# Redistribution of the node-block pipeline over the l0, l1a and l1b edge stages

A Trainium2 kernel in raw Bass, reviewed for correctness before it was run.

## The reference

~~~python
import numpy as np
import jax
import jax.numpy as jnp
def _softmax(x, axis=-1):
    return jax.nn.softmax(x, axis=axis)
def _gelu(x):
    return jax.nn.gelu(x, approximate=True)
def _silu(x):
    return jax.nn.silu(x)
def _sigmoid(x):
    return jax.nn.sigmoid(x)
def _layernorm(x, axis=-1, eps=1e-05):
    m = jnp.mean(x, axis=axis, keepdims=True)
    v = jnp.var(x, axis=axis, keepdims=True)
    return (x - m) / jnp.sqrt(v + eps)
def _scatter_add(tgt, idx, src, axis=0):
    return tgt.at[idx].add(src)
def _segment_sum(src, seg, n):
    return jax.ops.segment_sum(src, seg, n)
kernel_name = 'mk_gnn_resnorm_d4_gnn_r64_c64728'
def setup_inputs(seed: int=0):
    np.random.seed(seed)
    _w = jnp.asarray
    def _rec_inputs():
        import jax
        import jax.numpy as jnp
        _gk = jax.random.key(seed)
        x = -0.000202 + 1 * jax.random.normal(jax.random.fold_in(_gk, 1), (100000, 64), jnp.float32)
        src = jax.random.randint(jax.random.fold_in(_gk, 2), (25000,), 0, 100000, jnp.int32)
        dst = jnp.minimum((100000 * jax.random.uniform(jax.random.fold_in(_gk, 3), (25000,)) ** 2.0).astype(jnp.int32), 99999)
        _o = jnp.argsort(dst, stable=True)
        src = src[_o]
        dst = dst[_o]
        edge_attr_32 = -9.77346e-05 + 0.999888 * jax.random.normal(jax.random.fold_in(_gk, 12), (25000, 32), jnp.float32)
        edge_attr_8 = 0.000254156 + 0.999948 * jax.random.normal(jax.random.fold_in(_gk, 13), (25000, 8), jnp.float32)
        edge_type_16 = jax.random.randint(jax.random.fold_in(_gk, 15), (25000,), 0, 16, jnp.int32)
        edge_weight1 = jax.random.uniform(jax.random.fold_in(_gk, 16), (25000, 1), jnp.float32, 0.0, 0.999999)
        return (x, src, dst, edge_attr_32, edge_attr_8, edge_type_16, edge_weight1)
    x, src, dst, edge_attr_32, edge_attr_8, edge_type_16, edge_weight1 = _rec_inputs()
    def _L0_gnn_setup():
        import jax, jax.numpy as jnp
        import numpy as np
        N = 100000
        E = 25000
        IN = 64
        OUT = 64
        ED = 8
        H1 = OUT
        H2 = OUT // 2
        NEG_SLOPE = 0.01
        key = jax.random.key(seed)
        ks = jax.random.split(key, 16)
        s = 0.05
        x = jax.random.normal(ks[0], (N, IN), dtype=jnp.float32)
        edge_index = jax.random.randint(ks[1], (2, E), 0, N, dtype=jnp.int64)
        edge_attr = jax.random.normal(ks[2], (E, ED), dtype=jnp.float32)
        W_src = jax.random.normal(ks[3], (OUT, IN), dtype=jnp.float32) * s
        b_src = jnp.zeros((OUT,), jnp.float32)
        W_tgt = jax.random.normal(ks[4], (OUT, IN), dtype=jnp.float32) * s
        b_tgt = jnp.zeros((OUT,), jnp.float32)
        W_edge = jax.random.normal(ks[5], (OUT, ED), dtype=jnp.float32) * s
        b_edge = jnp.zeros((OUT,), jnp.float32)
        W1 = jax.random.normal(ks[6], (H1, 3 * OUT), dtype=jnp.float32) * s
        b1 = jnp.zeros((H1,), jnp.float32)
        W2 = jax.random.normal(ks[7], (H2, H1), dtype=jnp.float32) * s
        b2 = jnp.zeros((H2,), jnp.float32)
        W3 = jax.random.normal(ks[8], (1, H2), dtype=jnp.float32) * s
        b3 = jnp.zeros((1,), jnp.float32)
        return dict(x=x, edge_index=edge_index, edge_attr=edge_attr, W_src=W_src, b_src=b_src, W_tgt=W_tgt, b_tgt=b_tgt, W_edge=W_edge, b_edge=b_edge, W1=W1, b1=b1, W2=W2, b2=b2, W3=W3, b3=b3)
    _L0_gnn_all = _L0_gnn_setup()
    _L0_gnn_in = {k: v for k, v in _L0_gnn_all.items() if k in ('W_src', 'b_src', 'W_tgt', 'b_tgt', 'W_edge', 'b_edge', 'W1', 'b1', 'W2', 'b2', 'W3', 'b3')}
    del _L0_gnn_all
    def _L1_gnn_setup():
        import jax, jax.numpy as jnp
        import numpy as np
        N_NODES = 100000
        N_EDGES = 25000
        IN_FEAT = 64
        OUT_FEAT = 64
        key = jax.random.key(seed)
        ks = jax.random.split(key, 8)
        feature = jax.random.normal(ks[0], (N_NODES, IN_FEAT), dtype=jnp.float32)
        src = jax.random.randint(ks[1], (N_EDGES,), 0, N_NODES, dtype=jnp.int32)
        dst = jax.random.randint(ks[2], (N_EDGES,), 0, N_NODES, dtype=jnp.int32)
        W_out = jax.random.normal(ks[3], (IN_FEAT, OUT_FEAT), dtype=jnp.float32) / np.sqrt(IN_FEAT)
        b_out = jax.random.normal(ks[4], (OUT_FEAT,), dtype=jnp.float32) / np.sqrt(IN_FEAT)
        attn_w = jax.random.normal(ks[5], (2 * OUT_FEAT,), dtype=jnp.float32) / np.sqrt(2 * OUT_FEAT)
        res_W = jax.random.normal(ks[6], (IN_FEAT, OUT_FEAT), dtype=jnp.float32) / np.sqrt(IN_FEAT)
        res_b = jax.random.normal(ks[7], (OUT_FEAT,), dtype=jnp.float32) / np.sqrt(IN_FEAT)
        return {'feature': feature, 'src': src, 'dst': dst, 'W_out': W_out, 'b_out': b_out, 'attn_w': attn_w, 'res_W': res_W, 'res_b': res_b}
    _L1_gnn_all = _L1_gnn_setup()
    _L1_gnn_in = {k: v for k, v in _L1_gnn_all.items() if k in ('W_out', 'b_out', 'attn_w', 'res_W', 'res_b')}
    del _L1_gnn_all
    def _L2_gnn_setup():
        import jax, jax.numpy as jnp
        import numpy as np
        N_NODES = 100000
        N_EDGES = 25000
        NODE_IN = 64
        EDGE_DIM = 32
        NODE_OUT = 64
        key = jax.random.key(seed)
        ks = jax.random.split(key, 8)
        return {'nfeats': jax.random.normal(ks[0], (N_NODES, NODE_IN), dtype=jnp.float32), 'efeats': jax.random.normal(ks[1], (N_EDGES, EDGE_DIM), dtype=jnp.float32), 'src': jax.random.randint(ks[2], (N_EDGES,), 0, N_NODES, dtype=jnp.int32), 'dst': jax.random.randint(ks[3], (N_EDGES,), 0, N_NODES, dtype=jnp.int32), 'W_msg_w': jax.random.normal(ks[4], (NODE_IN + EDGE_DIM, NODE_OUT), dtype=jnp.float32) * 0.1, 'W_msg_b': jax.random.normal(ks[5], (NODE_OUT,), dtype=jnp.float32) * 0.1, 'W_apply_w': jax.random.normal(ks[6], (NODE_IN + NODE_OUT, NODE_OUT), dtype=jnp.float32) * 0.1, 'W_apply_b': jax.random.normal(ks[7], (NODE_OUT,), dtype=jnp.float32) * 0.1}
    _L2_gnn_all = _L2_gnn_setup()
    _L2_gnn_in = {k: v for k, v in _L2_gnn_all.items() if k in ('W_msg_w', 'W_msg_b', 'W_apply_w', 'W_apply_b')}
    del _L2_gnn_all
    def _L3_gnn_setup():
        import jax, jax.numpy as jnp
        import numpy as np
        N_NODES = 50000
        N_EDGES = 25000
        REL_NUM = 16
        D_IN = 64
        D_OUT = 64
        key = jax.random.key(seed)
        k_h, k_w, k_n, k_s, k_d, k_r = jax.random.split(key, 6)
        h = jax.random.normal(k_h, (N_NODES, D_IN), dtype=jnp.float32)
        limit = float(np.sqrt(6.0 / (D_IN + D_OUT)))
        weight = jax.random.uniform(k_w, (REL_NUM, D_IN, D_OUT), dtype=jnp.float32, minval=-limit, maxval=limit)
        norm = jax.random.uniform(k_n, (N_EDGES, 1), dtype=jnp.float32)
        src = jax.random.randint(k_s, (N_EDGES,), 0, N_NODES)
        dst = jax.random.randint(k_d, (N_EDGES,), 0, N_NODES)
        rel_type = jax.random.randint(k_r, (N_EDGES,), 0, REL_NUM)
        return {'h': h, 'weight': weight, 'norm': norm, 'src': src, 'dst': dst, 'rel_type': rel_type}
    _L3_gnn_all = _L3_gnn_setup()
    _L3_gnn_in = {k: v for k, v in _L3_gnn_all.items() if k in ('weight',)}
    del _L3_gnn_all
    return {'x': x, 'src': src, 'dst': dst, 'edge_attr_32': edge_attr_32, 'edge_attr_8': edge_attr_8, 'edge_type_16': edge_type_16, 'edge_weight1': edge_weight1, 'L0_gnn_W_src': _L0_gnn_in['W_src'], 'L0_gnn_b_src': _L0_gnn_in['b_src'], 'L0_gnn_W_tgt': _L0_gnn_in['W_tgt'], 'L0_gnn_b_tgt': _L0_gnn_in['b_tgt'], 'L0_gnn_W_edge': _L0_gnn_in['W_edge'], 'L0_gnn_b_edge': _L0_gnn_in['b_edge'], 'L0_gnn_W1': _L0_gnn_in['W1'], 'L0_gnn_b1': _L0_gnn_in['b1'], 'L0_gnn_W2': _L0_gnn_in['W2'], 'L0_gnn_b2': _L0_gnn_in['b2'], 'L0_gnn_W3': _L0_gnn_in['W3'], 'L0_gnn_b3': _L0_gnn_in['b3'], 'L1_gnn_W_out': _L1_gnn_in['W_out'], 'L1_gnn_b_out': _L1_gnn_in['b_out'], 'L1_gnn_attn_w': _L1_gnn_in['attn_w'], 'L1_gnn_res_W': _L1_gnn_in['res_W'], 'L1_gnn_res_b': _L1_gnn_in['res_b'], 'L2_gnn_W_msg_w': _L2_gnn_in['W_msg_w'], 'L2_gnn_W_msg_b': _L2_gnn_in['W_msg_b'], 'L2_gnn_W_apply_w': _L2_gnn_in['W_apply_w'], 'L2_gnn_W_apply_b': _L2_gnn_in['W_apply_b'], 'L3_gnn_weight': _L3_gnn_in['weight']}
def reference(x, src, dst, edge_attr_32, edge_attr_8, edge_type_16, edge_weight1, L0_gnn_W_src, L0_gnn_b_src, L0_gnn_W_tgt, L0_gnn_b_tgt, L0_gnn_W_edge, L0_gnn_b_edge, L0_gnn_W1, L0_gnn_b1, L0_gnn_W2, L0_gnn_b2, L0_gnn_W3, L0_gnn_b3, L1_gnn_W_out, L1_gnn_b_out, L1_gnn_attn_w, L1_gnn_res_W, L1_gnn_res_b, L2_gnn_W_msg_w, L2_gnn_W_msg_b, L2_gnn_W_apply_w, L2_gnn_W_apply_b, L3_gnn_weight):
    import jax
    import jax.numpy as jnp
    def _L0_gnn_ref(x, edge_index, edge_attr, W_src, b_src, W_tgt, b_tgt, W_edge, b_edge, W1, b1, W2, b2, W3, b3):
        import jax, jax.numpy as jnp
        import numpy as np
        N = 100000
        E = 25000
        IN = 64
        OUT = 64
        ED = 8
        H1 = OUT
        H2 = OUT // 2
        NEG_SLOPE = 0.01
        src, tgt = (edge_index[0], edge_index[1])
        x_source = x @ W_src.T + b_src
        x_target = x @ W_tgt.T + b_tgt
        edge_trans = edge_attr @ W_edge.T + b_edge
        combined = jnp.concatenate([x_source[src], x_target[tgt], edge_trans], axis=1)
        h = jax.nn.leaky_relu(combined @ W1.T + b1, NEG_SLOPE)
        h = jax.nn.leaky_relu(h @ W2.T + b2, NEG_SLOPE)
        e = (h @ W3.T + b3)[:, 0]
        e = jax.nn.relu(e)
        msg = e[:, None] * x_source[src]
        out = jax.ops.segment_sum(msg, tgt, num_segments=x.shape[0])
        return out + x_target
    def _L1_gnn_ref(feature, src, dst, W_out, b_out, attn_w, res_W, res_b):
        import jax, jax.numpy as jnp
        import numpy as np
        N_NODES = 100000
        N_EDGES = 25000
        IN_FEAT = 64
        OUT_FEAT = 64
        n = feature.shape[0]
        z = feature @ W_out + b_out
        d = z.shape[1]
        s_src = z @ attn_w[:d]
        s_dst = z @ attn_w[d:]
        e = jax.nn.gelu(s_src[src] + s_dst[dst], approximate=False)
        m = jax.ops.segment_max(e, dst, num_segments=n)
        m = jnp.where(jnp.isfinite(m), m, 0.0)
        ex = jnp.exp(e - m[dst])
        denom = jax.ops.segment_sum(ex, dst, num_segments=n)
        a = ex / jnp.maximum(denom[dst], 1e-20)
        h = jax.ops.segment_sum(a[:, None] * z[src], dst, num_segments=n)
        h = h + (feature @ res_W + res_b)
        return h
    def _L2_gnn_ref(nfeats, efeats, src, dst, W_msg_w, W_msg_b, W_apply_w, W_apply_b):
        import jax, jax.numpy as jnp
        import numpy as np
        N_NODES = 100000
        N_EDGES = 25000
        NODE_IN = 64
        EDGE_DIM = 32
        NODE_OUT = 64
        n_nodes = nfeats.shape[0]
        m = jnp.concatenate([nfeats[src], efeats], axis=-1) @ W_msg_w + W_msg_b
        s = jax.ops.segment_sum(m, dst, num_segments=n_nodes)
        cnt = jax.ops.segment_sum(jnp.ones((m.shape[0],), m.dtype), dst, num_segments=n_nodes)
        h_neigh = s / jnp.maximum(cnt, 1.0)[:, None]
        h = jnp.concatenate([nfeats, h_neigh], axis=-1) @ W_apply_w + W_apply_b
        return jax.nn.relu(h)
    def _L3_gnn_ref(h, weight, norm, src, dst, rel_type):
        import jax, jax.numpy as jnp
        import numpy as np
        N_NODES = 50000
        N_EDGES = 25000
        REL_NUM = 16
        D_IN = 64
        D_OUT = 64
        n_nodes = h.shape[0]
        transformed = jnp.einsum('nd,rdo->nro', h, weight)
        msg = transformed[src, rel_type] * norm
        agg = jax.ops.segment_sum(msg, dst, num_segments=n_nodes)
        return jax.nn.relu(agg)
    edge_index = jnp.stack([src, dst])
    x = _layernorm(x + _L0_gnn_ref(x, edge_index, edge_attr_8, L0_gnn_W_src, L0_gnn_b_src, L0_gnn_W_tgt, L0_gnn_b_tgt, L0_gnn_W_edge, L0_gnn_b_edge, L0_gnn_W1, L0_gnn_b1, L0_gnn_W2, L0_gnn_b2, L0_gnn_W3, L0_gnn_b3), axis=-1)
    x = _layernorm(x + _L1_gnn_ref(x, src, dst, L1_gnn_W_out, L1_gnn_b_out, L1_gnn_attn_w, L1_gnn_res_W, L1_gnn_res_b), axis=-1)
    x = _layernorm(x + _L2_gnn_ref(x, edge_attr_32, src, dst, L2_gnn_W_msg_w, L2_gnn_W_msg_b, L2_gnn_W_apply_w, L2_gnn_W_apply_b), axis=-1)
    x = _layernorm(x + _L3_gnn_ref(x, L3_gnn_weight, edge_weight1, src, dst, edge_type_16), axis=-1)
    return x
_drawn_inputs = setup_inputs
def setup_inputs(seed=0):
    import zlib
    import numpy as np
    out = dict(_drawn_inputs(seed))
    spreads = {'L0_gnn_b_src': (0.0, 0.8),
     'L0_gnn_b_tgt': (0.0, 0.1),
     'L0_gnn_b_edge': (0.0, 0.8),
     'L0_gnn_b1': (0.0, 0.8),
     'L0_gnn_b2': (0.0, 2.0)}
    factors = {'edge_attr_8': 8.0,
     'L0_gnn_W_src': 8.0,
     'L0_gnn_W_edge': 8.0,
     'L0_gnn_W1': 8.0,
     'L0_gnn_W2': 8.0,
     'L0_gnn_W3': 8.0,
     'L2_gnn_W_msg_b': 2.725}
    for name, (base, spread) in spreads.items():
        noise = np.random.default_rng([zlib.crc32(name.encode()), seed]).standard_normal(out[name].shape)
        drawn = base * np.exp(spread * noise) if base else spread * noise
        out[name] = jnp.asarray(drawn.astype(out[name].dtype))
    for name, factor in factors.items():
        out[name] = (out[name] * factor).astype(out[name].dtype)
    return out
~~~

## The kernel before

This version passed the check below.

Parts that the change does not touch are left out, as marked.

~~~python
from contextlib import ExitStack
import concourse.bass as bass
from concourse import mybir
F32 = mybir.dt.float32
BF16 = mybir.dt.bfloat16
I32 = mybir.dt.int32
ALU = mybir.AluOpType
ACT = mybir.ActivationFunctionType
AX = mybir.AxisListType
N, E, F, P = 100000, 25000, 64, 128
REL = 16
CW = 512
CH = -(-E // (2 * CW))
SLOTS = CH * 2 * CW
TILES = SLOTS // P
TPC = TILES // CH
RP = TILES // 2
NB = 4 * CH
NPAD = NB * 2 * CW
EPS = 1e-5
SLOPE = 0.01
NO_ROW = 1 << 20
NEG = -1.0e30
assert NPAD >= N and CH % 2 == 1
NODES = {"l0": (0, 27), "l1a": (27, 62), "l1b": (62, NB + 3)}
COLUMN = [n % 4 * 2 + n // 4 for n in range(TPC)]
LAST_TILES = [s for n, s in enumerate(COLUMN) if (CH - 1) * 2 * CW + n * P < E]
LOOK = [(0, 1, 2), (3, 4, 5), (6, 7)]
PIECES = ["eye", "cen", "w_src", "w_tgt", "w_srcT", "w1aT", "w1bT", "w1cT", "w2T", "w3rep",
          "res_wT", "w_outT", "w_tgtI", "attn_rep", "msg1", "app1", "app2", "w_edge", "msg2"]
COLS = ["b_src", "b_tgt", "b_edge", "b1", "b2", "b3", "res_b", "b_out", "msg_b", "app_b",
        "attn1_0", "attn1_1", "attn2_0", "attn2_1"]
ROWS = 16 * TPC
LN = {f"{what}{who}": 1 for what in ("sq", "ss", "sd", "rs") for who in "DS"}
BOTH = {"scan": 2, "carry": 2, "msg": 1, "cD": 1, "cS": 1, "D": 1, "S": 1, **LN}
STAGES = ["l0", "l1a", "l1b", "l2", "l3"]
COUNT = {
    "l0": {"rows": ROWS, "rowsD": ROWS, "turn": 1, "T": 1, "TD": 1, "D0": 1, "attr": 16, "stream": 32,
           "near": 16 * len(LOOK), "step": len(LOOK), "row": len(LOOK), "match": TPC, "look": len(LOOK),
           "xsT": 1, "z1": 1, "z1b": 1, "h1": 1, "z2": 1, "z2b": 1, "h2": 1, "e": 1, "eg": 1, "xs": 1, "T2": 1, "DT": 1, "tab": 16,
           **BOTH},
    "l1a": {"rows": ROWS, "turn": 1, "T": 1, "ST": 1, "s": 1, "sc": 1},
    "l1b": {"stream": 64, "T2": 1, "DT": 1, "tab": 16, **BOTH},
    "l2": {"rows": ROWS, "turn": 1, "T": 1, "attr": 16, "stream": 32, "inv": 32, "xsT": 1, "yS": 1, "rS": 1, "m": 1,
           "addS": 1, "yD": 1, "rD": 1, "tab": 16, **BOTH},
    "l3": {"rows": ROWS, "turn": 2, "T": 2, "rel": 32, "stream": 32, "xw": 1, "xAB": 2, "mask": REL, "pair": REL // 2,
           "rD": 1, "scan": 2, "carry": 2, "cD": 1, "addD": 1, "D": 1, "sqD": 1, "ssD": 1, "sdD": 1, "rsD": 1,
           "out": ROWS},
    "a": {"in": 16, "stored": 16, **{w: 1 for w in (
        "c0", "c1", "c2", "T1", "T2", "x1T", "x2T", "y", "r", "sq0", "sq1", "sq2", "ss0", "ss1", "ss2", "sd0", "sd1",
        "sd2", "rs0", "rs1", "rs2", "x1", "x2", "c2s", "out")}},
}
RINGS = {"rows": 4, "rowsD": 4, "attr": 2, "stream": 2, "inv": 2, "rel": 2, "tab": 2, "out": 2, "in": 2, "stored": 2}
def chunk(c):
    return 0 <= c < CH
def block(i):
    return 0 <= i < NB
def nodes(stage, t, steps):
    lo, hi = NODES[stage]
    return range(lo + (hi - lo) * t // steps, lo + (hi - lo) * (t + 1) // steps)
def build(nc, x, xT, dst_col, nxt_col, src_col, src_run, dst_run, base_col, place, attr8T, attr32T,
          rel_flat, weight_col, wpack, cpack, relpack, out):
    with ExitStack() as ctx:
        def sb(name, shape, dt=F32):
            return ctx.enter_context(nc.sbuf_tensor(name, shape, dt))
        sems = {}
        def sem(name):
            if name not in sems:
                sems[name] = ctx.enter_context(nc.semaphore(name))
            return sems[name]
        def ring_of(stage, what):
            return 1 if stage == "a" and what == "out" else RINGS.get(what, 1)
        def signal(name, c):
            stage, _, what = name.partition("_")
            ring = ring_of(stage, what)
            own = f"a_{what}" if stage == "a" else what
            assert what in COUNT[stage], name
            return sem(own if ring == 1 else f"{own}{c % ring}")
        def done(name, c, part=None):
            if c < 0 or part == 0 and c == 0:
                return sem("consts"), 1
            stage, _, what = name.partition("_")
            ring, per = ring_of(stage, what), COUNT[stage][what]
            earlier = STAGES[:STAGES.index(stage)] if stage in STAGES else []
            before = sum(COUNT[s].get(what, 0) * len(range(c % ring, CH, ring)) for s in earlier)
            return signal(name, c), before + per * (c // ring) + (per if part is None else part)
        dtab = [nc.dram_tensor(f"dtab{l}", (SLOTS, F), F32, kind="Internal").ap() for l in (1, 2, 3)]
        keep_flat = nc.dram_tensor("keep_flat", (SLOTS,), F32, kind="Internal").ap()
        inv_flat = nc.dram_tensor("inv_flat", (SLOTS,), F32, kind="Internal").ap()
        attn_flat = nc.dram_tensor("attn_flat", (SLOTS,), F32, kind="Internal").ap()
        S = sb("S", [P, CH * CW])
        D = sb("D", [P, CH * CW])
        dstc = sb("dstc", [P, TILES], I32)
        srcc = sb("srcc", [P, TILES], I32)
        nxtc = sb("nxtc", [P, TILES], I32)
        qcol = sb("qcol", [P, TILES], I32)
        outc = sb("outc", [P, TILES], I32)
        wcol = sb("wcol", [P, TILES])
        key = sb("key", [P, TILES])
        spot = sb("spot", [P, TILES])
        sc = sb("sc", [P, 2, TILES])
        stream = sb("stream", [P, 2, 2, CW])
        attr = sb("attr", [F, 2, CW])
        w = sb("w", [P, len(PIECES), P])
        cols = sb("cols", [P, len(COLS)])
        relw = sb("relw", [P, REL // 2, F])
        relid = sb("relid", [P, REL // 2])
        folded = sb("folded", [P, 5, P])
        edge1 = sb("edge1", [16, P])
        attn_w = sb("attn_w", [P, 4])
        fcol = sb("fcol", [P, 3])
        ones_b = sb("ones_b", [P, P], BF16)
        one = sb("one", [1, 1])
        epsc = sb("epsc", [P, 2])
        brow = sb("brow", [P, 3, CW], BF16)
        NT = sb("NT", [P, 13, CW])
        EB = sb("EB", [P, 12, CW])
        small = sb("small", [P, 2, 3, 8])
        asmall = sb("asmall", [P, 3, 3, 8])
        token = sb("token", [1, 4])
        carry = sb("carry", [P, 1])
        runs = sb("runs", [RP, 4, 2, P])
        rowbuf = sb("rowbuf", [1, 4, TILES + 2])
        ends = sb("ends", [RP, 4, 2])
        first = sb("first", [RP, 2])
        table = sb("table", [RP, 2, P + 1])
        base = sb("base", [RP, 2])
        placec = sb("placec", [P, P])
        near = sb("near", [RP, 3, 3 * P], I32)
        step = sb("step", [RP, 2, 2, 3 * P])
        bank = [ctx.enter_context(nc.psum_tensor(f"bank{i}", [P, CW], F32)) for i in range(8)]
        def W(name, k=P, m=P):
            return w[0:k, PIECES.index(name), 0:m]
        def col(name, m=P):
            return cols[0:m, COLS.index(name):COLS.index(name) + 1]
        A1, B1, M0, M1, WOC = (folded[:, i, :] for i in range(5))
        eye = W("eye")
        cen = W("cen")
        def rows64(t):
            return t.rearrange("p (s f) -> p s f", f=F)
        def bcast8(t):
            return t.rearrange("p (s o) -> p s o", o=1).broadcast_to([P, 8, F])
        def cs(c):
            return bass.ds(c * CW, CW)
        def tc(c):
            return bass.ds(c * TPC, TPC)
        def quarter(t, j):
            return t[:, j * P:(j + 1) * P]
        def chunk_rows(t, c, s):
            return t[:, c * CW + s * F:c * CW + (s + 1) * F]
        def half_row(flat, c, h):
            return flat[bass.ds(c * 2 * CW + h * CW, CW)].rearrange("(o n) -> o n", o=1).broadcast_to([F, CW])
        node_in = [NT[:, 0, :], NT[:, 1, :]]
        node_sq = [NT[:, 2, :], NT[:, 3, :], NT[:, 4, :]]
        node_x1, node_x1T = NT[:, 5, :], NT[:, 6, :]
        node_x2, node_x2T = [NT[:, 7, :], NT[:, 8, :]], NT[:, 9, :]
        node_r, node_out = NT[:, 10, :], [NT[:, 11, :], NT[:, 12, :]]
        xsT, h1, h2 = [EB[:, i, :] for i in (0, 1)], EB[:, 2, :], EB[:, 3, :]
        eg, msg = EB[:, 4, :], EB[:, 5, :]
        agg = EB[:, 6, :]
        sqD, sqS = EB[:, 7, :], EB[:, 8, :]
        dn = [EB[:, 9, :], EB[:, 10, :]]
        junk = EB[:, 11, :]
        msg2, agg2 = [EB[:, 5, :], EB[:, 2, :]], [EB[:, 6, :], EB[:, 3, :]]
        rS, rD, cadd = EB[:, 2, :], EB[:, 3, :], EB[:, 11, :]
        xAB = [EB[:, 2, :], EB[:, 3, :]]
        xw2 = NT[:, 11:13, :].rearrange("p a n -> p (a n)")
        relB = [NT[:, 8, :], NT[:, 9, :]]
        rL = NT[:, 10, :]
        def rt(i):
            return EB[0:RP, i, 0:2 * P].rearrange("p (g n) -> p g n", g=2)
        block_ = ctx.enter_context(nc.Block())
        @block_.sync
        def _(sp):
            sp.dma_start(dstc[:, :], dst_col).then_inc(sem("dstc_in"), 16)
            sp.dma_start(srcc[:, :], src_col).then_inc(sem("srcc_in"), 16)
            sp.dma_start(w[:, :, :], wpack.rearrange("p (n m) -> p n m", m=P)).then_inc(sem("weights_in"), 16)
            sp.dma_start(cols[:, :], cpack).then_inc(sem("weights_in"), 16)
            sp.dma_start(relw[:, :, :], relpack[:, 0:REL // 2 * F].rearrange("p (k m) -> p k m", m=F)
                         ).then_inc(sem("weights_in"), 16)
            sp.dma_start(relid[:, :], relpack[:, REL // 2 * F:]).then_inc(sem("weights_in"), 16)
            for i, at in enumerate((P, P + 1, P + 2, 1, 2)):
                sp.dma_start(rt(7 + i).bitcast(I32),
                             dst_run[at:at + SLOTS].rearrange("(g p n) -> p g n", g=2, n=P)
                             ).then_inc(sem("runs_in"), 16)
            sp.dma_start(base[:, :], base_col).then_inc(sem("runs_in"), 16)
            sp.dma_start(placec[:, :], place.rearrange("(o n) -> o n", o=1).broadcast_to([P, P])
                         ).then_inc(sem("runs_in"), 16)
            sp.dma_start(nxtc[:, :], nxt_col).then_inc(sem("index_in"), 16)
            sp.dma_start(wcol[:, :], weight_col).then_inc(sem("index_in"), 16)
            def node_load(i):
                if block(i):
                    sp.wait_ge(*done("a_c0", i - 2))
                    sp.dma_start(node_in[i % 2], xT[:, cs(i)]).then_inc(signal("a_in", i), 16)
            def node_store(i):
                if block(i):
                    sp.wait_ge(*done("a_out", i))
                    sp.dma_start(out[bass.ds(i * 1024, 1024), :].rearrange("(p s) f -> p (s f)", p=P),
                                 node_out[i % 2]).then_inc(signal("a_stored", i), 16)
            def node_io(i):
                node_load(i + 1)
                node_store(i - 3)
            def attr_in(c):
                if chunk(c):
                    sp.wait_ge(*done("l0_z1", c - 2))
                    sp.dma_start(attr[0:16, c % 2, :], attr8T[:, cs(c)]).then_inc(signal("l0_attr", c), 16)
            def near_in(c, g):
                if chunk(c):
                    sp.wait_ge(*done("l0_step", c - 1, g + 1))
                    n = len(LOOK[g]) * P
                    sp.dma_start(near[:, g, 0:n],
                                 src_run[bass.ds(c * 2 * CW + LOOK[g][0] * P, n)].rearrange("(o n) -> o n", o=1)
                                 .broadcast_to([RP, n])).then_inc(signal("l0_near", c), 16)
            def keep_in(stage, c):
                if chunk(c):
                    sp.wait_ge(*done(f"{stage}_scan", c - 2))
                    for h in range(2):
                        sp.dma_start(stream[h * F:(h + 1) * F, 0, c % 2, :], half_row(keep_flat, c, h)
                                     ).then_inc(signal(f"{stage}_stream", c), 16)
            node_load(0)
            attr_in(0)
            for g in range(len(LOOK)):
                near_in(0, g)
            sp.wait_ge(sem("keep_run"), 1)
            sp.dma_start(keep_flat.rearrange("(g p n) -> p g n", g=2, n=P), runs[:, 0, :, :]
                         ).then_inc(sem("flat_out"), 16)
            sp.wait_ge(sem("flat_out"), 16)
            keep_in("l0", 0)
            for t in range(CH + 2):
                for i in nodes("l0", t, CH + 2):
                    node_load(i + 1)
                attr_in(t + 1)
                near_in(t + 1, 0)
                near_in(t + 1, 1)
                for i in nodes("l0", t, CH + 2):
                    node_store(i - 3)
                near_in(t + 1, 2)
                keep_in("l0", t + 1)
            for t in range(CH + 1):
                for i in nodes("l1a", t, CH + 1):
                    node_io(i)
            sp.wait_ge(sem("inv_run"), 1)
# ... lines 243 to 256 left out
            for t in range(-1, CH + 1):
                attn_in(t + 1)
                keep_in("l1b", t + 1)
                if t >= 0:
                    for i in nodes("l1b", t, CH + 1):
                        node_io(i)
            def inv_in(c):
# ... lines 264 to 282 left out
            sp.wait_ge(*done("l2_scan", CH - 1))
            sp.wait_ge(*done("a_x2T", NB - 1))
            for c in range(CH):
                rel_in(c)
                keep_in("l3", c)
            for i in (NB - 2, NB - 1):
                sp.wait_ge(*done("a_stored", i))
            for c in (CH - 2, CH - 1):
                sp.wait_ge(*done("l3_out", c))
        @block_.gpsimd
        def _(pool):
# ... lines 294 to 336 left out
            pool.wait_ge(*done("l0_look", CH - 1))
            for c in layer("l1a", "l0", 1, qcol):
                pass
            def node_scale(i):
# ... lines 341 to 347 left out
            for t in range(CH + 1):
                if chunk(t):
                    pool.wait_ge(*done("l1b_stream", t))
                    pool.wait_ge(*done("l1b_scan", t - 2))
                    pool.tensor_tensor(msg2[t % 2], S[:, cs(t)], stream[:, 1, t % 2, :], ALU.mult
                                       ).then_inc(signal("l1b_msg", t), 1)
                for i in nodes("l1b", t, CH + 1):
                    node_scale(i)
            for c in layer("l2", "l1b", 2, qcol):
                pass
            def final_scatter(c):
                pool.wait_ge(*done("l3_D", c))
                carry_waits()
                for s in tiles_of(c):
                    pool.indirect_dma_start(
                        out[:, :], bass.IndirectOffsetOnAxis(ap=outc[:, c * TPC + s:c * TPC + s + 1], axis=0),
                        dn[c % 2][:, s * F:(s + 1) * F], None,
                        bounds_check=last_node, oob_is_err=False).then_inc(signal("l3_out", c), share(c))
            for i in (NB - 2, NB - 1):
                pool.wait_ge(*done("a_stored", i))
            for c in layer("l3", "l2", 3, qcol):
# ... lines 369 to 373 left out
        def _(pe):
# ... lines 375 to 474 left out
            for t in range(CH + 2):
                f, m, b = t, t - 1, t - 2
                ns = nodes("l0", t, CH + 2)
                for i in ns:
                    node_first(i)
# ... lines 480 to 533 left out
            for t in range(CH + 1):
                if chunk(t):
                    pe.wait_ge(*done("l1a_rows", t))
                    pe.wait_ge(*(done("l1a_ST", t - 1) if t else done("l0_DT", CH - 1)))
                    turn(bank[4], S[:, cs(t)]).then_inc(signal("l1a_T", t), 1)
                for i in nodes("l1a", t, CH + 1):
                    node_step(i)
                if chunk(t - 1):
# ... lines 542 to 562 left out
            for t in range(CH + 1):
                if chunk(t):
                    pe.wait_ge(*done("l1b_S", t - 1))
                    tile_product(bank[5], [(S[:, cs(t)], M1)], 1).then_inc(signal("l1b_cS", t), 1)
                for i in nodes("l1b", t, CH + 1):
                    node_step(i)
                if chunk(t - 1):
# ... lines 570 to 577 left out
            pe.wait_ge(*done("l1b_DT", CH - 1))
            pe.wait_ge(*done("a_c2s", NB - 1))
            pe.wait_ge(*done("a_x2", NB - 1))
            for t in range(CH + 2):
                f, m, b = t, t - 1, t - 2
# ... lines 583 to 640 left out
        def _(act):
# ... lines 642 to 703 left out
            for t in range(CH + 2):
                f, m, b = t, t - 1, t - 2
                ns = nodes("l0", t, CH + 2)
                if chunk(m):
                    act.wait_ge(*done("l0_z2", m))
# ... lines 709 to 719 left out
                if chunk(b):
                    ln_square("l0", "D", bank[7][:, :], sqD, "l0_cD", b)
                if chunk(m):
                    act.wait_ge(*done("l0_e", m))
# ... lines 724 to 727 left out
                if chunk(b):
                    ln_dev("l0", "D", b)
                if chunk(f):
                    act.wait_ge(*done("l0_z1", f))
# ... lines 732 to 736 left out
                if chunk(b):
                    store_tab("l0", 1, b, dn[b % 2])
                if chunk(m):
                    ln_square("l0", "S", bank[6][:, :], sqS, "l0_cS", m)
                    ln_dev("l0", "S", m)
                if chunk(b):
                    turn_D("l0", b, bank[4])
            for t in range(CH + 1):
                if chunk(t):
                    act.wait_ge(*done("l1a_T", t))
                    act.activation(S[:, cs(t)], bank[4][:, :], ACT.Copy).then_inc(signal("l1a_ST", t), 1)
                for i in nodes("l1a", t, CH + 1):
                    node_step(i)
            act.wait_ge(sem("l1_dve"), 1)
# ... lines 751 to 753 left out
            for t in range(CH + 1):
                f, b = t, t - 1
                if chunk(f):
                    ln_square("l1b", "S", bank[5][:, :], sqS, "l1b_cS", f)
                if chunk(b):
                    ln_dev("l1b", "D", b)
                if chunk(f):
                    ln_dev("l1b", "S", f)
                for i in nodes("l1b", t, CH + 1):
                    node_step(i)
                if chunk(b):
                    store_tab("l1b", 2, b, dn[b % 2])
                    turn_D("l1b", b, bank[7])
                if chunk(f):
                    ln_square("l1b", "D", bank[6][:, :], sqD, "l1b_cD", f)
            act.wait_ge(*done("l1b_cD", CH - 1))
            for t in range(CH + 2):
# ... lines 771 to 793 left out
            act.wait_ge(*done("l2_S", CH - 1))
            act.wait_ge(*done("a_c2", NB - 1))
            for t in range(CH + 2):
                f, b = t, t - 2
# ... lines 798 to 809 left out
        def _(dve):
# ... lines 811 to 993 left out
            for t in range(CH + 2):
                f, m, b = t, t - 1, t - 2
                ns = nodes("l0", t, CH + 2)
                for i in ns:
                    node_first(i)
# ... lines 999 to 1008 left out
                if chunk(b):
                    ln_reduce("l0", "D", sqD, b)
                    ln_inverse("l0", "D", b)
                    dve.wait_ge(*done("l0_tab", b - 2))
                    dve.wait_ge(*done("l0_T2", b - 2))
# ... lines 1014 to 1023 left out
                if chunk(m):
                    ln_reduce("l0", "S", sqS, m)
                    ln_inverse("l0", "S", m)
                    dve.wait_ge(*done("l0_xsT", m))
                    ln_apply(S[:, cs(m)], bank[6][:, :], small[:, 1, 2, :]).then_inc(signal("l0_S", m), 1)
# ... lines 1029 to 1034 left out
                    dve.wait_ge(*done("l0_cD", m - 1))
                    scan_half("l0", m, agg, msg, 0)
                    scan_half("l0", m, agg, msg, 1)
                if chunk(f):
                    match(f, 2)
            count_edges()
            for t in range(CH + 1):
                for i in nodes("l1a", t, CH + 1):
                    node_step(i)
                if chunk(t - 1):
# ... lines 1045 to 1073 left out
            for t in range(CH + 1):
                f, b = t, t - 1
                if chunk(f):
                    dve.wait_ge(*done("l1b_stream", f))
                    dve.wait_ge(*done("l1b_msg", f))
                    dve.wait_ge(*done("l1b_cD", f - 2))
                    scan_half("l1b", f, agg2[f % 2], msg2[f % 2], 0)
                    scan_half("l1b", f, agg2[f % 2], msg2[f % 2], 1)
                if chunk(b):
                    ln_reduce("l1b", "D", sqD, b)
                if chunk(f):
                    ln_reduce("l1b", "S", sqS, f)
                if chunk(b):
                    ln_inverse("l1b", "D", b)
                    dve.wait_ge(*(done("l1b_tab", b - 2) if b >= 2 else done("l0_tab", CH - 2 + b)))
                    dve.wait_ge(*done("l1b_T2", b - 2))
                    ln_apply(dn[b % 2], bank[6][:, :], small[:, 0, 2, :]).then_inc(signal("l1b_D", b), 1)
                if chunk(f):
                    ln_inverse("l1b", "S", f)
                    ln_apply(S[:, cs(f)], bank[5][:, :], small[:, 1, 2, :]).then_inc(signal("l1b_S", f), 1)
                for i in nodes("l1b", t, CH + 1):
                    node_step(i, False)
            dve.wait_ge(*done("l1b_carry", CH - 1))
# ... lines 1097 to 1137 left out
            def mask(c, q):
                for h in range(2):
# ... lines 1140 to 1146 left out
                    dve.scalar_tensor_tensor(NT[:, 4 * h + q % 4, :],
                                             (stream[:, 1, c % 2, :], relB[c % 2])[h].bitcast(I32),
                                             relid[:, q:q + 1], xAB[h], ALU.is_equal, ALU.mult
                                             ).then_inc(signal("l3_mask", c), 1)
            for i in (NB - 2, NB - 1):
                dve.wait_ge(*done("a_stored", i))
            for t in range(CH + 2):
# ... lines 1154 to 1184 left out
def kernel(**inputs):
# ... lines 1186 to 1191 left out
    H = F
# ... lines 1193 to 1206 left out
    xp[:N] = x
    xT = np.ascontiguousarray(xp.reshape(NB, P, 4, 2, F).transpose(3, 4, 0, 2, 1).reshape(P, NB * CW))
    def bd(a):
        k, m = a.shape
# ... lines 1211 to 1265 left out
    aps = [nc.dram_tensor(f"in_{k}", v.shape, mb.dt.from_np(v.dtype), kind="ExternalInput").ap()
           for k, v in arrays.items()]
    o = nc.dram_tensor("out_0", (NPAD, F), F32, kind="ExternalOutput").ap()
# ... lines 1269 to 1272 left out
~~~

## The change

The kernel hides the dense work on 100 node blocks behind the three edge loops, and `NODES` says which blocks go with which loop. The change gives l0 46 blocks, l1a 38 and the l1b loop 19 pipeline steps, where the split was 27, 35 and 41. The longer l0 stage is meant to absorb more node work, so that l1b, which is on the critical path, carries less. Nothing else changes, because every engine takes its block list from `nodes(stage, t, steps)`.

~~~diff
--- before.py
+++ after.py
@@ -21,9 +21,9 @@
 SLOPE = 0.01
 NO_ROW = 1 << 20
 NEG = -1.0e30
 assert NPAD >= N and CH % 2 == 1
-NODES = {"l0": (0, 27), "l1a": (27, 62), "l1b": (62, NB + 3)}
+NODES = {"l0": (0, 46), "l1a": (46, 84), "l1b": (84, NB + 3)}
 COLUMN = [n % 4 * 2 + n // 4 for n in range(TPC)]
 LAST_TILES = [s for n, s in enumerate(COLUMN) if (CH - 1) * 2 * CW + n * P < E]
 LOOK = [(0, 1, 2), (3, 4, 5), (6, 7)]
 PIECES = ["eye", "cen", "w_src", "w_tgt", "w_srcT", "w1aT", "w1bT", "w1cT", "w2T", "w3rep",
~~~

## The check

The check is the build for the chip, then a run in the instruction-level simulator with its race detector on. The run must end, and the outputs must be finite and agree with the reference within bounds. The ways it can end:

A. it passes
B. a data race: two accesses to the same memory (SBUF, PSUM or DRAM) that nothing orders, a PSUM bank conflict among them
C. a semaphore race: a wait that different increments can meet, or an increment or clear that is not ordered with a wait and can change what the wait sees
D. deadlock or hang: instructions wait on each other for ever, whether the build finds the cycle, the simulator stops, or the run times out
E. NaN or inf turns up in an output or on the way
F. wrong values: finite, but they differ from the reference by more than the check allows
G. a read of memory that was never written or still holds another tile's data, or an access out of bounds
H. the build refuses the kernel: no space, an operand or instruction that the hardware rules do not allow, or a check of the builder such as low-precision accumulation
I. the chip stops the program with an error

## The review, before the run

**What changes per trip.** CH is 25 and NB is 100. The l0 loop has 27 trips, so (0, 27) gave exactly one block per trip. With (0, 46), t=0 gives {0}, t=1 gives {1, 2}, t=2 gives {3, 4} and t=3 gives {5}; 19 of the 27 trips now carry two. l1a goes from 35 to 38 over 26 trips, still one or two. l1b goes from 41 to 19 over 26 trips, so zero or one.

**Coverage and counts: safe.** The ranges join at 46 and 84 and end at NB + 3 = 103, so `node_store(i - 3)` still reaches block 99. `done("a_…", i)` depends only on the block index, because `earlier` is empty for stage "a". Final waits such as `done("a_c2s", NB - 1)` keep their values.

**l1a: safe.** PE, ACT and DVE each run a whole `node_step(i)` before the next one. Two blocks per trip already occurred there with 35.

**l1b: safe.** An empty range only skips work. The handover to `node_scale` on GpSimd and `node_step(i, False)` on VectorE moves to block 84 on all engines together. The handover existed before at 62 with the same lags.

**SBUF sharing: safe.** Node tiles are in `NT` and `asmall`, edge tiles in `EB` and `small`. The l3 reuse of `NT` is guarded by waits on NB - 1 and NB - 2.

**SP in l0: safe in itself.** In trip 1, `node_load(2)` waits for `a_c0` of block 0 and `node_load(3)` for block 1. Block 2 is requested before the second wait. The stores come before `near_in(t + 1, 2)`, as they did.

**l0 on PE, ACT and DVE: least trust.** Here the node step is not run whole. PE and DVE run `for i in ns: node_first(i)` at the top of the trip, and the rest of the node work lies further down. With one block per trip, PE's `node_first(i)` needs only results of earlier trips. With two, `node_first(i + 1)` runs ahead of the remainder of block i on the same engine.

ACT begins a trip with `act.wait_ge(*done("l0_z2", m))` and does its node work after that. In trip 1, m is 0. Suppose PE's `node_first` issues the c0 matmul, as its name and the `a_c0` signal suggest:

- `node_first(2)` must wait until block 1's c0 bank has been read, which means sq0(1) and then x1(1).
- x1(1) needs rs0(1), which needs sd0(1), a square root on ACT in trip 1.
- ACT stands at `l0_z2` for chunk 0.
- PE issues z2 for m, most likely after the `node_first` loop of the same trip, so it cannot get there.

That closes a cycle: PE waits for x1(1), x1(1) waits for ACT, and ACT waits for PE. DVE can close one too if its `node_first(2)` waits for ACT results of block 2 before the rest of block 1 has run.

The escape from the c0 bank wait would be two PSUM banks for c0. The Trainium skill's PSUM page gives eight banks per partition. Edges visibly use 4, 6 and 7 in l0 and 4 to 7 over the stages. c0, c1, c2, T1, T2 and y must share what is left, so a second c0 bank is unlikely. `node_x1`, `node_x1T` and `node_sq` (one per layer) are single buffers too. The bodies of `node_first` and lines 480 to 533 are not shown, so the c0 bank and the place of z2 are inferred.

**Races.** Waits go by block index, so the detector should find the same orderings as in l1a. A risk remains if the split order lets an `asmall` entry be overwritten without a wait, but the stall would probably come first.

**Numerics and build.** No arithmetic, shape, operand or allocation changes.

Chances: A 0.27, B 0.04, C 0.02, D 0.62, E 0.01, F 0.02, G 0.01, H 0.005, I 0.005.

Forecast: D

## The result

The version deadlocked.

~~~text
DeadlockException: Deadlock detected!
simulate(): machine quiescent with 8 timeline(s) still parked — deadlock:
  core 0 I-107: parked on SemWait { wait: SyncWait { sync_type: semaphore, id: 114, ant_name: Some("step"), wait_mode: sem_ge_imm, wait_value: Some(6), wait_reg: None }, receive_overhead_ns: 0 }
  core 0 I-10931: parked on SemWait { wait: SyncWait { sync_type: semaphore, id: 165, ant_name: Some("z2"), wait_mode: sem_ge_imm, wait_value: Some(1), wait_reg: None }, receive_overhead_ns: 4 }
  core 0 I-15892: parked on SemWait { wait: SyncWait { sync_type: semaphore, id: 206, ant_name: Some("z2b"), wait_mode: sem_ge_imm, wait_value: Some(1), wait_reg: None }, receive_overhead_ns: 7 }
  core 0 I-15894: parked on DeviceAcquire { device: Engine { engine: DVE, component: WAIT_STAGE }, role: OTHER, parts: DeviceParts { mask: 65535, mode: 0 } }
  core 0 I-15896: parked on DeviceAcquire { device: Engine { engine: DVE, component: WAIT_STAGE }, role: OTHER, parts: DeviceParts { mask: 65535, mode: 0 } }
  core 0 I-15898: parked on DeviceAcquire { device: Engine { engine: DVE, component: WAIT_STAGE }, role: OTHER, parts: DeviceParts { mask: 65535, mode: 0 } }
  core 0 I-1748: parked on SemWait { wait: SyncWait { sync_type: semaphore, id: 144, ant_name: Some("look"), wait_mode: sem_ge_imm, wait_value: Some(75), wait_reg: None }, receive_overhead_ns: 8 }
  core 0 I-3058: parked on SemWait { wait: SyncWait { sync_type: semaphore, id: 161, ant_name: Some("a_x1"), wait_mode: sem_ge_imm, wait_value: Some(2), wait_reg: None }, receive_overhead_ns: 12 }
  Core 0: DVE waits for ACT, ACT waits for PE, PE waits for DVE.
  Core 0: DVE is stuck at I-15892 (TensorScalarPtr, kernel.py:1005): z2b (Sem206) is 0 and must be >= 1. ACT I-10932 (Activation, kernel.py:710) would add 1, but comes 1 instruction after I-10931, where ACT is stuck; 24 more instructions would add to it.
  Core 0: ACT is stuck at I-10931 (EventSemaphore, just before kernel.py:710): z2 (Sem165) is 0 and must be >= 1. PE I-3072 (Matmult, kernel.py:483) would add 1, but comes 12 instructions after I-3058, where PE is stuck; 24 more instructions would add to it.
  Core 0: PE is stuck at I-3058 (EventSemaphore, just before kernel.py:433): a_x1 (Sem161) is 1 and must be >= 2. DVE I-15899 (TensorTensor, kernel.py:901) would add 1, but comes 4 instructions after I-15892, where DVE is stuck; 98 more instructions would add to it.
[cut]
~~~

## Why

The cause is `NODES = {"l0": (0, 46), "l1a": (46, 84), "l1b": (84, NB + 3)}`, in its l0 entry. The l0 loop has CH + 2 = 27 trips.

- Before, (0, 27) gave trip t exactly block t.
- After, trip 0 has range(0, 46·1//27) = {0}, and trip 1 has range(46·1//27, 46·2//27) = {1, 2}. Trip 1 is the first with two blocks.

**Placing the message.** Both edge signals add one per chunk, 25 in all. The `z2` and `z2b` counters stand at 0 with one named adder and 24 more, so both waits are for chunk 0. In l0 that is m = t - 1 = 0, hence trip 1. `a_x1` adds one per block, 100 in all. It stands at 1, I-15899 would add the second, and 98 more follow. The wait for 2 is therefore `done("a_x1", 1)`, block 1.

**Code order in trip 1:**

- PE first runs `for i in ns: node_first(i)`. The wait for x1 of block 1 (just before line 433, in a helper) comes before its z2 matmul at line 483.
- ACT first has `act.wait_ge(*done("l0_z2", m))`, then line 710, which adds z2b.
- DVE first runs its own `node_first` loop, then line 1005, which needs z2b. Only after that comes line 901, which adds x1 of block 1.

So PE holds z2 behind x1(1). ACT holds z2b behind z2. DVE holds x1(1) behind z2b. None can move.

**Which block asks.** The wait on x1(1) belongs to the turn of block 2. Suppose block 1's own turn asked for it ahead of z2. Then the version before, whose trip 1 held block 1 and had the same code order, would have stopped too, and it passed. With one block per trip, block 2's turn fell in trip 2, after the trip in which DVE adds x1 of block 1.

**Bystanders.** The SP wait `step` ≥ 6 is `near_in(2, 2)`: 3·1 + 3. It lies in SP's trip 1, after `node_load(3)`, so `a_c0` of block 1 had already come. The `look` ≥ 75 wait on GpSimd is `pool.wait_ge(*done("l0_look", CH - 1))`, 3·25. The three parked on DVE's `WAIT_STAGE` are queued behind line 1005. The l1a and l1b entries of `NODES` take no part in this stop.

**Repair.** None is shown. The smallest that the evidence supports gives l0 at most one block per trip, that is at most 27 blocks. Restoring the old line does it, and that version passed.

Keeping l1b light with `"l0": (0, 27), "l1a": (27, 84)` is not run. It gives l1a two or three blocks per trip, where at most two had run. Keeping 46 blocks in l0 would need this cycle broken another way, for example with PE's z2 ahead of the second `node_first`; whether that is enough is not known. It is not run, and the lines that would have to move are left out. Any of these would have to remove the cycle itself; there is no check to silence here.

**Not settled.** The print does not tell why block 2's turn needs x1(1): a shared PSUM bank, a single buffer, or work on the previous block done inside the next one's turn. Lines 480 to 482 could also hold the call, though the shown `node_first` loop is the likely place. Whether further stops wait behind this one, in later trips or in l1a and l1b, was not reached.

## On a chip

Yes, it would hang: the cycle lies in the engines' own instruction streams and semaphores, and no timing can break it. The Trainium skill's PSUM page says that VectorE and ScalarE queues are strict FIFO and that matmuls start in program order, and its page "Debugging Trainium Hangs" lists unsatisfiable semaphore waits as a cause of hangs, which end in a timeout. No chip run is shown.

## The review in hindsight

The forecast was right. What decided it was comparing the trip's shape with the loop body: "Here the node step is not run whole", and with two blocks "`node_first(i + 1)` runs ahead of the remainder of block i on the same engine". It then named PE waiting for x1(1), ACT at `l0_z2` for chunk 0, and z2 behind PE's `node_first` loop in trip 1. The tool's message shows the first two, and it places z2 at line 483, behind the stuck wait and below that loop in the code.

One link differs. The review had x1(1) held up through "rs0(1), which needs sd0(1), a square root on ACT". The tool shows DVE stopped sooner, at line 1005, waiting for the edge signal z2b, with x1(1) merely later in DVE's order. What stops DVE first is edge work in its order; whether x1(1) would also have had to wait for ACT's sd0(1) is not shown. Line 1005 is left out above.

The second cycle it offered, in which DVE's `node_first(2)` waits for ACT, is not the one that happened: DVE was already past that loop. The guess of a single c0 bank as the reason for the x1(1) wait remains unproved, and the review marked the bank as inferred.

## What to carry to other kernels

When a change alters how many work items a loop trip carries, look for bodies that split an item into a first part and a remainder with other work between them. With two items, the second item's first part runs ahead of the first item's remainder, so check, for each wait in that first part, that what meets it does not stand, on any engine, behind a wait for something that the waiting engine issues later. Compute the ranges for the first trips and write each engine's order for the first trip with two items. A final count that still adds up proves nothing about such a cycle.
